# Batch 0's LoRA layer recast as a seven-product Winograd scheme and spread through batch 1's expert groups, with the whole schedule retuned

A Trainium2 kernel in Tile, reviewed for correctness before it was run.

## The reference

~~~python
import numpy as np
import jax
import jax.numpy as jnp
def _softmax(x, axis=-1):
    return jax.nn.softmax(x, axis=axis)
def _gelu(x):
    return jax.nn.gelu(x, approximate=True)
def _silu(x):
    return jax.nn.silu(x)
def _sigmoid(x):
    return jax.nn.sigmoid(x)
def _layernorm(x, axis=-1, eps=1e-05):
    m = jnp.mean(x, axis=axis, keepdims=True)
    v = jnp.var(x, axis=axis, keepdims=True)
    return (x - m) / jnp.sqrt(v + eps)
def _scatter_add(tgt, idx, src, axis=0):
    return tgt.at[idx].add(src)
def _segment_sum(src, seg, n):
    return jax.ops.segment_sum(src, seg, n)
kernel_name = 'mk_cond_resid_d2_seqx_r4_f39e4c'
def setup_inputs(seed: int=0):
    np.random.seed(seed)
    _w = jnp.asarray
    def _rec_inputs():
        import jax
        import jax.numpy as jnp
        _rk = jax.random.key(seed)
        x = 7.22e-05 + 1 * jax.random.normal(jax.random.fold_in(_rk, 1), (2, 1024, 256), jnp.float32)
        _lenS = 1024 - jax.random.randint(jax.random.fold_in(_rk, 7), (2,), 0, max(1, 1024 // 4) + 1, jnp.int32)
        _lenS2 = 1024 - jax.random.randint(jax.random.fold_in(_rk, 8), (2,), 0, max(1, 1024 // 4) + 1, jnp.int32)
        cond_8 = -0.104238 + 1.01173 * jax.random.normal(jax.random.fold_in(_rk, 11), (2, 8), jnp.float32)
        return (x, cond_8)
    x, cond_8 = _rec_inputs()
    def _L0_cond_setup():
        import jax, jax.numpy as jnp
        import numpy as np
        TOP_K = 2
        NUM_MOE_LAYERS = 12
        def _gemma_mlp(x, gate_w, up_w, down_w):
            g = jnp.einsum('bsh,hi->bsi', x, gate_w)
            u = jnp.einsum('bsh,hi->bsi', x, up_w)
            return jnp.einsum('bsi,ih->bsh', jax.nn.gelu(g, approximate=True) * u, down_w)
        key = jax.random.key(seed)
        ks = jax.random.split(key, 8)
        B, S, H, I, E = (32, 64, 256, 1024, 8)
        std = 0.02
        return {'x': jax.random.normal(ks[0], (B, S, H), jnp.float32), 'router_logits': jax.random.normal(ks[1], (B, E), jnp.float32), 'skill_gate': jax.random.normal(ks[2], (E, H, I), jnp.float32) * std, 'skill_up': jax.random.normal(ks[3], (E, H, I), jnp.float32) * std, 'skill_down': jax.random.normal(ks[4], (E, I, H), jnp.float32) * std, 'shared_gate': jax.random.normal(ks[5], (H, I), jnp.float32) * std, 'shared_up': jax.random.normal(ks[6], (H, I), jnp.float32) * std, 'shared_down': jax.random.normal(ks[7], (I, H), jnp.float32) * std}
    _L0_cond_all = _L0_cond_setup()
    _L0_cond_in = {k: v for k, v in _L0_cond_all.items() if k in ('skill_gate', 'skill_up', 'skill_down', 'shared_gate', 'shared_up', 'shared_down')}
    del _L0_cond_all
    def _L1_cond_setup():
        import jax, jax.numpy as jnp
        import numpy as np
        R = 16
        ALPHA = 32.0
        SCALING = ALPHA / R
        key = jax.random.key(seed)
        ks = jax.random.split(key, 6)
        B, T, C, O, E = (16, 375, 256, 256, 8)
        x = jax.random.normal(ks[0], (B, T, C), dtype=jnp.float32)
        w = jax.random.uniform(ks[1], (B, E), dtype=jnp.float32)
        W_base = jax.random.normal(ks[2], (O, C), dtype=jnp.float32) * 0.02
        b_base = jax.random.normal(ks[3], (O,), dtype=jnp.float32) * 0.02
        As = jax.random.normal(ks[4], (E, R, C), dtype=jnp.float32) * 0.02
        Bs = jax.random.normal(ks[5], (E, O, R), dtype=jnp.float32) * 0.02
        return {'x': x, 'w': w, 'W_base': W_base, 'b_base': b_base, 'As': As, 'Bs': Bs}
    _L1_cond_all = _L1_cond_setup()
    _L1_cond_in = {k: v for k, v in _L1_cond_all.items() if k in ('W_base', 'b_base', 'As', 'Bs')}
    del _L1_cond_all
    return {'x': x, 'cond_8': cond_8, 'L0_cond_skill_gate': _L0_cond_in['skill_gate'], 'L0_cond_skill_up': _L0_cond_in['skill_up'], 'L0_cond_skill_down': _L0_cond_in['skill_down'], 'L0_cond_shared_gate': _L0_cond_in['shared_gate'], 'L0_cond_shared_up': _L0_cond_in['shared_up'], 'L0_cond_shared_down': _L0_cond_in['shared_down'], 'L1_cond_W_base': _L1_cond_in['W_base'], 'L1_cond_b_base': _L1_cond_in['b_base'], 'L1_cond_As': _L1_cond_in['As'], 'L1_cond_Bs': _L1_cond_in['Bs']}
def reference(x, cond_8, L0_cond_skill_gate, L0_cond_skill_up, L0_cond_skill_down, L0_cond_shared_gate, L0_cond_shared_up, L0_cond_shared_down, L1_cond_W_base, L1_cond_b_base, L1_cond_As, L1_cond_Bs):
    import jax
    import jax.numpy as jnp
    def _L0_cond_ref(x, router_logits, skill_gate, skill_up, skill_down, shared_gate, shared_up, shared_down):
        import jax, jax.numpy as jnp
        import numpy as np
        TOP_K = 2
        NUM_MOE_LAYERS = 12
        def _gemma_mlp(x, gate_w, up_w, down_w):
            g = jnp.einsum('bsh,hi->bsi', x, gate_w)
            u = jnp.einsum('bsh,hi->bsi', x, up_w)
            return jnp.einsum('bsi,ih->bsh', jax.nn.gelu(g, approximate=True) * u, down_w)
        B = x.shape[0]
        E = skill_gate.shape[0]
        rw = jax.nn.softmax(router_logits.astype(jnp.float32), axis=-1)
        w, sel = jax.lax.top_k(rw, TOP_K)
        w = w / w.sum(axis=-1, keepdims=True)
        w = w.astype(x.dtype)
        scale = 1.0 / NUM_MOE_LAYERS
        w = scale * w + (1.0 - scale) * jax.lax.stop_gradient(w)
        dense_w = jnp.zeros((B, E), x.dtype).at[jnp.arange(B)[:, None], sel].add(w)
        def step(acc, params):
            g, u, d, we = params
            return (acc + we[:, None, None] * _gemma_mlp(x, g, u, d), None)
        out, _ = jax.lax.scan(step, jnp.zeros_like(x), (skill_gate, skill_up, skill_down, dense_w.T))
        out = out + _gemma_mlp(x, shared_gate, shared_up, shared_down)
        return out
    def _L1_cond_ref(x, w, W_base, b_base, As, Bs):
        import jax, jax.numpy as jnp
        import numpy as np
        R = 16
        ALPHA = 32.0
        SCALING = ALPHA / R
        out = jnp.einsum('btc,oc->bto', x, W_base) + b_base
        h = jnp.einsum('btc,erc->bter', x, As)
        lora = jnp.einsum('bter,eor,be->bto', h, Bs, w)
        return out + lora * SCALING
    x = x + _L0_cond_ref(x, cond_8, L0_cond_skill_gate, L0_cond_skill_up, L0_cond_skill_down, L0_cond_shared_gate, L0_cond_shared_up, L0_cond_shared_down)
    x = x + _L1_cond_ref(x, cond_8, L1_cond_W_base, L1_cond_b_base, L1_cond_As, L1_cond_Bs)
    return x
_drawn_inputs = setup_inputs
def setup_inputs(seed=0):
    import zlib
    import numpy as np
    out = dict(_drawn_inputs(seed))
    spreads = {}
    factors = {'L1_cond_b_base': 3.283}
    for name, (base, spread) in spreads.items():
        noise = np.random.default_rng([zlib.crc32(name.encode()), seed]).standard_normal(out[name].shape)
        drawn = base * np.exp(spread * noise) if base else spread * noise
        out[name] = jnp.asarray(drawn.astype(out[name].dtype))
    for name, factor in factors.items():
        out[name] = (out[name] * factor).astype(out[name].dtype)
    return out
~~~

## The kernel before

This version passed the check below.

~~~python
from contextlib import ExitStack
import concourse.bass as bass
import concourse.tile as tile
from concourse import mybir
from concourse._compat import with_exitstack
F32 = mybir.dt.float32
BF16 = mybir.dt.bfloat16
F32R = mybir.dt.float32r
U32 = mybir.dt.uint32
I32 = mybir.dt.int32
AF = mybir.ActivationFunctionType
ALU = mybir.AluOpType
P = 128
TB = 512
TOP_K = 2
SCALING = 2.0
PIECE = 2
REGULAR = {
    "P1g": -3.9, "P2g": -1.8, "P1u": -0.9, "S1": -0.9, "r1g": -0.8, "A hi": -0.3, "r1 added g": 0.9,
    "r1u": 1.1, "P6g": 2.7, "u2g": 2.7, "P6u": 4.6, "P2u": 5.0, "u2u": 6.0, "S2": 6.7, "P7g": 7.3, "S4": 7.3,
    "P5g": 7.6, "S3": 7.7, "A1 lo": 7.8, "load": 7.9, "u3g": 8.5, "P5g mix": 9.6, "P7u": 10.6,
    "r1 added u": 12.2, "P5u": 12.7, "P4g": 13.2, "u3 added g": 13.3, "gelu 00": 14.1, "act 00": 14.1,
    "u3u": 14.2, "S hi": 14.8, "P3g": 15.5, "P4u": 15.7, "S lo": 16.0, "gelu 11": 16.0, "gelu 10": 16.1,
    "hi 00": 17.0, "u3 added u": 17.8, "act 11": 18.0, "P3u": 18.1, "u2 added g": 18.1, "act 10": 18.4,
    "hi 11": 18.8, "down 00 0": 19.7, "u2 added u": 20.8, "gelu 01": 20.8, "lo 00": 21.2, "act 01": 23.3,
    "hi 10": 25.6, "lo 10": 25.6, "lo 11": 25.7, "down 00 1": 26.2, "hi 01": 28.6, "down 10 0": 29.0,
    "down 10 1": 31.1, "lo 01": 31.6, "A2 lo": 31.6, "D hi": 34.0, "down 11 0": 34.2, "down 11 1": 34.2,
    "down 01 0": 34.3, "D1 lo": 34.3, "down 01 1": 34.5, "D0 lo": 36.4,
}
MOVED = {
    33: -4.6, 40: 6.9, 59: -0.5, 75: -1.5, 87: -22.6, 100: 1.7, 101: 3.2, 190: 0.2, 1587: 10.8, 1599: 5.5,
    1605: 5.0,
}
WARM = 27
LEN = 22
class Ring:
    def __init__(self, pool, n, shape, dtype, name):
        self.tiles = [pool.tile(shape, dtype, name=f"{name}{i}", tag=f"{name}{i}") for i in range(n)]
        self.n = 0
    def next(self):
        self.n += 1
        return self.tiles[(self.n - 1) % len(self.tiles)]
@with_exitstack
def moe_then_lora(ctx: ExitStack, tc: tile.TileContext, x, cond, skill, shared, piece0, second, outT):
    nc = tc.nc
    B, T, NC, _, _ = x.shape
    E = cond.shape[1]
    C = NC * P
    G2 = 2 * P
    PW = 4 * G2 + PIECE * C
    NPC = skill.shape[0] // (E * P)
    assert NC == 2 and T == 2
    sb = ctx.enter_context(tc.tile_pool(name="sb", bufs=1))
    pp = ctx.enter_context(tc.tile_pool(name="pp", bufs=1, space=bass.MemoryType.PSUM))
    plan = []
    def at(t, f, *args):
        plan.append((round(t + MOVED.get(len(plan), 0), 1), len(plan), f, args))
    def reg(g, name, f, *args):
        at(g * LEN + REGULAR[name], f, *args)
    def const(shape, dtype, name):
        return sb.tile(shape, dtype, name=name, tag=name)
    raw_ring = Ring(sb, 3, [P, PW], F32, "w_raw")
    wa_ring = Ring(sb, 2, [P, 2, 3 * G2], F32R, "wa")
    sf = const([P, 4 * G2], F32, "sf")
    ws_ring = Ring(sb, 2, [P, 2, 4 * G2], F32R, "ws")
    wd_ring = Ring(sb, 2, [P, 2, PIECE * C], F32R, "wd")
    x_buf = Ring(sb, 12, [P, 2, TB], F32R, "x").tiles
    xr_ring = Ring(sb, 5, [P, TB], F32, "xr")
    ge_ring = Ring(sb, 3, [P, TB], F32, "ge")
    act_ring = Ring(sb, 3, [P, TB], F32, "act")
    acts_ring = Ring(sb, 7, [P, 2, TB], F32R, "acts")
    part = {(m, h): const([P, TB], F32, f"{m}_{'gu'[h]}") for m in ("r1", "u2", "u3") for h in (0, 1)}
    sum_ring = {h: Ring(sb, 2, [P, TB], F32, f"c_{'gu'[h]}") for h in (0, 1)}
    xa = {(b, t): const([P, NC, TB], F32, f"xa{b}{t}") if b < B - 1 else
          raw_ring.tiles[t][:, 0:NC * TB].rearrange("p (c n) -> p c n", c=NC)
          for b in range(B) for t in range(T)}
    bank = {(m, h): pp.tile([P, TB], F32, name=f"ps_{m}{'gu'[h]}", tag=f"{m}{h}")
            for m in "ad" for h in (0, 1)}
    y = [[pp.tile([P, TB], F32, name=f"y{t}{c}", tag=f"y{t}{c}") for c in range(NC)] for t in range(T)]
    logits = const([P, B, E], F32, "logits")
    row = const([P, NPC], I32, "row")
    top = const([P, B, 8], F32, "top")
    gap = const([P, B], F32, "gap")
    ex = const([P, B], F32, "ex")
    sel = const([P, B, 8], U32, "sel")
    idx = const([P, B, TOP_K, NPC], I32, "idx")
    den = const([P, B], F32, "den")
    gate_w = const([P, TOP_K, B], F32, "gate_w")
    def router_load():
        nc.sync.dma_start(out=logits, in_=bass.AP(cond.tensor, 0, [[0, P], [E, B], [1, E]]))
        nc.gpsimd.iota(row, pattern=[[1, NPC]], base=0, channel_multiplier=NPC)
    def router():
        for b in range(B):
            nc.vector.max(out=top[:, b, :], in_=logits[:, b, :])
        nc.vector.tensor_tensor(gap, top[:, :, 1], top[:, :, 0], ALU.subtract)
        for b in range(B):
            nc.vector.max_index(out=sel[:, b, :], in_max=top[:, b, :], in_values=logits[:, b, :])
        for b in range(B):
            nc.vector.scalar_tensor_tensor(
                idx[:, b], sel[:, b, 0:TOP_K].unsqueeze(2).to_broadcast([P, TOP_K, NPC]), float(P * NPC),
                row.unsqueeze(1).to_broadcast([P, TOP_K, NPC]), ALU.mult, ALU.add,
            )
    def gate_exp():
        nc.scalar.activation(ex, gap, AF.Exp)
    def gate_weights():
        nc.vector.tensor_scalar(den, ex, 1.0, None, ALU.add)
        nc.vector.reciprocal(gate_w[:, 0, :], den)
        nc.vector.tensor_tensor(gate_w[:, 1, :], ex, gate_w[:, 0, :], ALU.mult)
    def gelu_table():
        nc.scalar.activation(den, nc.const_aps.tensor(0.0, [P, B], F32), AF.Gelu_apprx_tanh)
    def hi_of(pair, src, eng):
        (eng.copy if eng is nc.scalar else eng.tensor_copy)(pair[:, 0, :], src)
    def lo_of(pair, src, eng):
        eng.tensor_tensor(pair[:, 1, :], src, pair[:, 0, :].bitcast(F32), ALU.subtract)
    groups = [(b, s, q) for b in range(B) for s in range(1 + TOP_K) for q in range(NPC)]
    NG = len(groups)
    raw, wa, ws, wd = {}, {}, {}, {}
    blk_of = {"A11": 0, "A12": 1, "A22": 2, "A21": 3}
    def raw_block(g, name):
        i = blk_of[name]
        return raw[g][:, i * G2:(i + 1) * G2]
    def load_w(g):
        b, s, q = groups[g]
        raw[g] = raw_ring.next()
        if s == 0:
            nc.sync.dma_start(out=raw[g], in_=shared[q * P:(q + 1) * P, :])
        else:
            nc.gpsimd.indirect_dma_start(
                out=raw[g], out_offset=None, in_=skill,
                in_offset=bass.IndirectOffsetOnAxis(ap=idx[:, b, s - 1, q:q + 1], axis=0),
                bounds_check=E * P * NPC - 1,
            )
    def load_first(lo, hi):
        if 0 not in raw:
            raw[0] = raw_ring.next()
        nc.sync.dma_start(out=raw[0][:, lo:hi], in_=piece0[lo * P:hi * P].rearrange("(p c) -> p c", p=P))
    def ssum(i):
        return sf[:, i * G2:(i + 1) * G2]
    def weight_sum(g, i, eng):
        a, b, op = (
            (raw_block(g, "A21"), raw_block(g, "A22"), ALU.add),
            (ssum(0), raw_block(g, "A11"), ALU.subtract),
            (raw_block(g, "A11"), raw_block(g, "A21"), ALU.subtract),
            (raw_block(g, "A12"), ssum(1), ALU.subtract),
        )[i]
        eng.tensor_tensor(ssum(i), a, b, op)
    def split_wa(g, lo, hi, f, eng):
        if g not in wa:
            wa[g] = wa_ring.next()
        cols = slice(lo * G2, hi * G2)
        f(wa[g][:, :, cols], raw[g][:, lo * G2:hi * G2], eng)
    def split_a21(g, f, eng):
        if g not in ws:
            ws[g] = ws_ring.next()
        f(ws[g][:, :, 0:G2], raw_block(g, "A21"), eng)
    def split_ws(g, lo, hi, f, eng):
        if g not in ws:
            ws[g] = ws_ring.next()
        cols = slice(lo * G2, hi * G2)
        f(ws[g][:, :, cols], sf[:, cols], eng)
    def split_wd(g, lo, hi, f, eng):
        if g not in wd:
            wd[g] = wd_ring.next()
        f(wd[g][:, :, lo * C:hi * C], raw[g][:, 4 * G2 + lo * C:4 * G2 + hi * C], eng)
    xraw, xs = {}, {}
    halves = [bass.ts(n, TB // 2) for n in range(2)]
    def load_x(b, k, j, n=slice(0, TB)):
        if (b, k, j) not in xraw:
            xraw[b, k, j] = xr_ring.next()
        nc.sync.dma_start(out=xraw[b, k, j][:, n], in_=x[b, j, k][:, n])
    def x_sum(b, i, eng):
        if i == 3:
            xraw[b, "T3"] = xr_ring.next()
            eng.tensor_tensor(xraw[b, "T3"], xraw[b, 1, 1], xraw[b, 0, 1], ALU.subtract)
        elif i == 1:
            eng.tensor_tensor(xraw[b, 0, 0], xraw[b, 0, 1], xraw[b, 0, 0], ALU.subtract)
        elif i == 2:
            eng.tensor_tensor(xraw[b, 0, 1], xraw[b, 1, 1], xraw[b, 0, 0], ALU.subtract)
        else:
            eng.tensor_tensor(xraw[b, 0, 1], xraw[b, 1, 0], xraw[b, 0, 1], ALU.subtract)
    moving = {"P1": (0, 0), "P2": (1, 0), "B12": (0, 1), "P3": (1, 1), "P5": (0, 0), "P6": (0, 1),
              "P7": "T3", "P4": (0, 1)}
    x_at = [{"B12": 0, "P1": 1, "P2": 2, "P3": 3, "P6": 4, "P5": 5, "P7": 6, "P4": 7},
            {"P1": 8, "P2": 9, "P6": 10, "P5": 11, "P7": 0, "P4": 1, "P3": 2}]
    xa_at = [3, 7]
    def split_x(b, p, f, eng, n=slice(0, TB)):
        xs[b, p] = x_buf[x_at[b][p]]
        m = moving[p]
        f(xs[b, p][:, :, n], xraw[(b, m) if m == "T3" else (b, *m)][:, n], eng)
    stationary = {"P1": ("a", 0), "P2": ("a", 1), "P4": ("a", 2),
                  "P5": ("s", 0), "P6": ("s", 1), "P7": ("s", 2), "P3": ("s", 3)}
    def product(ps, terms, start=True):
        parts = [p for (lh, ll), (rh, rl) in terms for p in ((lh, rh), (ll, rh), (lh, rl))]
        for n, (l, r) in enumerate(parts):
            nc.tensor.matmul(ps, lhsT=l, rhs=r, start=(start and n == 0), stop=(n == len(parts) - 1),
                             skip_group_check=True)
    def block_product(g, h, p, ps, start):
        kind, i = stationary[p]
        w = (wa if kind == "a" else ws)[g]
        o = i * G2 + h * P
        x = xs[groups[g][0], p]
        product(bank[ps, h], [((w[:, 0, o:o + P], w[:, 1, o:o + P]), (x[:, 0, :], x[:, 1, :]))], start)
    plain_bank = {(ij, h): bank[m, h] for ij, m in (((0, 0), "a"), ((1, 0), "d"), ((1, 1), "d")) for h in (0, 1)}
    plain_bank.update({((0, 1), h): y[1][h] for h in (0, 1)})
    def plain_product(g, ij, k, cols=slice(0, TB)):
        i, j = ij
        w, o = ((wa[g], 0), (wa[g], 1), (ws[g], 0), (wa[g], 2))[2 * i + k]
        x = xs[groups[g][0], (("P1", "B12"), ("P2", "P3"))[k][j]]
        for n, (wp, xp) in enumerate(((0, 0), (1, 0), (0, 1))):
            for h in (0, 1):
                c = o * G2 + h * P
                nc.tensor.matmul(plain_bank[ij, h][:, cols], lhsT=w[:, wp, c:c + P], rhs=x[:, xp, cols],
                                 start=(k == 0 and n == 0 and cols.start == 0), stop=(n == 2),
                                 skip_group_check=True)
    def keep(m, h):
        nc.scalar.copy(part[m, h], bank["a", h])
    sums, ge, act, acts = {}, {}, {}, {}
    def add_part(g, h, ij, m):
        sums[g, h, ij] = sum_ring[h].next()
        nc.vector.tensor_tensor(sums[g, h, ij], bank["d", h], part[m, h], ALU.add)
    def result(g, h, ij):
        if g == 0:
            return plain_bank[ij, h]
        return bank["a", h] if ij == (1, 0) else sums[g, h, ij]
    def gelu(g, ij):
        ge[g, ij] = ge_ring.next()
        nc.scalar.activation(ge[g, ij], result(g, 0, ij), AF.Gelu_apprx_tanh)
    def times_up(g, ij):
        b, s, q = groups[g]
        act[g, ij] = act_ring.next()
        if s == 0:
            nc.vector.tensor_tensor(act[g, ij], ge[g, ij], result(g, 1, ij), ALU.mult)
        else:
            nc.vector.scalar_tensor_tensor(
                act[g, ij], ge[g, ij], gate_w[:, s - 1, b:b + 1], result(g, 1, ij), ALU.mult, ALU.mult
            )
    def act_hi(g, ij):
        acts[g, ij] = acts_ring.next()
        hi_of(acts[g, ij], act[g, ij], nc.scalar)
    def act_lo(g, ij):
        lo_of(acts[g, ij], act[g, ij], nc.vector)
    def down(g, ij, half):
        b, s, q = groups[g]
        i, j = ij
        first = s == 0 and q == 0 and ij in ((0, 0), (1, 1) if g else (0, 1))
        last = s == TOP_K and q == NPC - 1 and ij in ((1, 0), (0, 1))
        a, w = acts[g, ij], wd[g]
        parts = [(n, c) for n in range(3) for c in range(NC)]
        for n, c in parts[:3] if half == 0 else parts[3:]:
            wp, ap = ((0, 0), (1, 0), (0, 1))[n]
            o = i * C + c * P
            nc.tensor.matmul(y[j][c], lhsT=w[:, wp, o:o + P], rhs=a[:, ap, :],
                             start=first and n == 0, stop=last and n == 2, skip_group_check=True)
    lora = {}
    lin = const([P, (2 + NC) * C + B + NC], F32, "lora_in")
    As_sb, BsT_sb, wbT_sb = lin[:, 0:C], lin[:, C:2 * C], lin[:, 2 * C:(2 + NC) * C]
    mix, bias_sb = lin[:, (2 + NC) * C:(2 + NC) * C + B], lin[:, (2 + NC) * C + B:]
    lora_A = const([P, 2, C], F32R, "lora_A")
    lora_B = const([P, 2, C], F32R, "lora_B")
    sbf = const([P, C], F32, "sbf")
    wef = const([P, NC * C], F32, "wef")
    def load_lora():
        nc.sync.dma_start(out=lin, in_=second)
    def weff_scale(b):
        nc.gpsimd.tensor_scalar(sbf, BsT_sb, mix[:, b:b + 1], SCALING, ALU.mult, ALU.mult)
    def weff_mix(b, ps):
        for c in range(NC):
            parts = ((0, 0), (0, 1), (1, 0))
            for n, (l, r) in enumerate(parts):
                nc.tensor.matmul(ps[:, c * C:(c + 1) * C], lhsT=lora_A[:, l, c * P:(c + 1) * P],
                                 rhs=lora_B[:, r, :], start=(c == 0 and n == 0), stop=(n == 2),
                                 skip_group_check=True)
    def weff_keep(ps):
        nc.scalar.copy(wef, ps)
    def weff_add():
        nc.gpsimd.tensor_tensor(wef, wef, wbT_sb, ALU.add)
    def weff_split(b, f, eng):
        if ("W", b) not in lora:
            lora["W", b] = const([P, 2, NC * C], F32R, f"lora_W{b}")
        f(lora["W", b], wef, eng)
    xres, xas = {}, {}
    def load_res(b, t, c):
        xres[b, t, c] = xr_ring.next()
        nc.sync.dma_start(out=xres[b, t, c], in_=x[b, t, c])
    def finish_y(b, t, c):
        nc.vector.tensor_tensor(xa[b, t][:, c, :], y[t][c], xres[b, t, c], ALU.add)
    def split_xa(b, t, c, f, eng):
        xas[b, t, c] = x_buf[xa_at[b] + NC * t + c]
        f(xas[b, t, c], xa[b, t][:, c, :], eng)
    free_banks = [bank[m, h] for m in "ad" for h in (0, 1)]
    outs = {}
    def second_layer(b, t, oc, n=slice(0, TB)):
        o = outs[b, t, oc] = free_banks[(2 * t + oc) % 4]
        W = lora["W", b]
        terms = []
        for c in range(NC):
            w = slice(c * C + oc * P, c * C + (oc + 1) * P)
            x = xas[b, t, c]
            terms.append(((W[:, 0, w], W[:, 1, w]), (x[:, 0, n], x[:, 1, n])))
        product(o[:, n], terms)
    stores = [sf[:, i * TB:(i + 1) * TB] for i in range(NC)] + [
        part[m, h] for m in ("u3", "u2") for h in (0, 1)] + ge_ring.tiles[:2]
    def store(b, t, oc, n=slice(0, TB)):
        r = stores[(b * T + t) * NC + oc][:, n]
        nc.vector.scalar_tensor_tensor(r, outs[b, t, oc][:, n], bias_sb[:, oc:oc + 1],
                                       xa[b, t][:, oc, n], ALU.add, ALU.add)
        if (b, t) != (0, 0):
            nc.sync.dma_start(out=outT[b, t, oc][:, n], in_=r)
        elif oc == NC - 1:
            nc.sync.dma_start(out=outT[b, t].rearrange("c p n -> p c n"),
                              in_=sf.rearrange("p (c n) -> p c n", c=NC))
    def warm_up():
        ones = nc.const_aps.tensor(1.0, [P, P], BF16)
        for _ in range(WARM):
            nc.tensor.matmul(y[0][0][:, 0:P], lhsT=ones, rhs=ones, start=True, stop=True)
    V, A, G = nc.vector, nc.scalar, nc.gpsimd
    at(-30, warm_up)
    at(-30, gelu_table)
    at(-30, load_first, 0, G2)
    at(-29.9, load_x, 0, 0, 0, halves[0])
    at(-29.8, load_first, 3 * G2, 4 * G2)
    at(-29.6, load_first, G2, 2 * G2)
    at(-29.5, load_x, 0, 1, 0)
    at(-29.4, load_first, 2 * G2, 3 * G2)
    at(-29.7, load_x, 0, 0, 1)
    at(-29.3, load_x, 0, 1, 1)
    at(-29.25, load_first, 4 * G2, PW)
    at(-29.2, load_w, 1)
    at(-29.1, router_load)
    at(17, load_w, 2)
    at(40, load_lora)
    at(-1.0, split_wa, 0, 0, 1, hi_of, A)
    at(-0.9, split_wa, 0, 0, 1, lo_of, V)
    at(-1.0, split_x, 0, "P1", hi_of, V, halves[0])
    at(-0.8, split_x, 0, "P1", lo_of, V, halves[0])
    at(0.0, split_a21, 0, hi_of, A)
    at(0.1, split_a21, 0, lo_of, V)
    at(0.7, split_wa, 0, 1, 2, hi_of, A)
    at(0.8, split_wa, 0, 1, 2, lo_of, V)
    at(0.9, split_x, 0, "P2", hi_of, V)
    at(1.0, split_x, 0, "P2", lo_of, V)
    at(1.2, split_wa, 0, 2, 3, hi_of, A)
    at(1.3, split_wa, 0, 2, 3, lo_of, V)
    at(0.5, split_x, 0, "B12", hi_of, V)
    at(0.6, split_x, 0, "B12", lo_of, V)
    at(7.5, split_x, 0, "P3", hi_of, A)
    at(9.5, split_x, 0, "P3", lo_of, V)
    at(9.6, split_wd, 0, 0, 2, hi_of, A)
    at(10.5, split_wd, 0, 0, 2, lo_of, V)
    at(11.0, x_sum, 0, 1, V)
    at(26.0, router)
    at(2 * LEN + 4.0, gate_exp)
    at(2 * LEN + 4.1, gelu_table)
    at(2 * LEN + 8.5, gate_weights)
    at(13.0, x_sum, 0, 2, V)
    at(14.0, split_x, 0, "P6", hi_of, A)
    at(14.5, split_x, 0, "P6", lo_of, V)
    at(15.0, split_x, 0, "P5", hi_of, A)
    at(15.5, split_x, 0, "P5", lo_of, V)
    at(8.0, x_sum, 0, 3, V)
    at(22.0, split_x, 0, "P7", hi_of, A)
    at(23.0, split_x, 0, "P7", lo_of, G)
    at(25.0, x_sum, 0, 4, G)
    at(27.5, split_x, 0, "P4", hi_of, A)
    at(28.5, split_x, 0, "P4", lo_of, G)
    for n, ij in enumerate(((0, 0), (1, 0), (0, 1), (1, 1))):
        t = (6, 8, 10, 16)[n]
        for k in range(2):
            at(((2, 6), (4, 8), (5, 10), (16, 18))[n][k], plain_product, 0, ij, k,
               *((halves[0],) if n == k == 0 else ()))
        at(t + 4.1, gelu, 0, ij)
        at(t + 5.1, times_up, 0, ij)
        at(t + 6.1, act_hi, 0, ij)
        at(t + 7.0, act_lo, 0, ij)
        for half in range(2):
            at(((14, 15), (20, 21), (26, 31), (32, 35))[n][half], down, 0, ij, half)
    at(13.0, split_wa, 1, 0, 2, hi_of, A)
    at(13.5, split_wa, 1, 0, 2, lo_of, G)
    at(14.0, weight_sum, 1, 0, G)
    at(15.0, weight_sum, 1, 1, G)
    at(17.0, split_ws, 1, 0, 2, hi_of, A)
    at(18.0, split_ws, 1, 0, 2, lo_of, V)
    at(18.0, weight_sum, 1, 2, G)
    at(19.0, weight_sum, 1, 3, G)
    at(20.0, split_ws, 1, 2, 4, hi_of, A)
    at(20.2, split_ws, 1, 2, 4, lo_of, V)
    at(24.0, split_wa, 1, 2, 3, hi_of, A)
    at(24.1, split_wa, 1, 2, 3, lo_of, G)
    at(26.0, split_wd, 1, 0, 2, hi_of, A)
    at(27.0, split_wd, 1, 0, 2, lo_of, V)
    products = (
        ("P1", "a", True), ("P2", "d", True), ("P6", "a", False), ("P5", "d", True),
        ("P7", "a", False), ("P4", "a", False), ("P3", "d", False),
    )
    sum_of = {(0, 0): "r1", (1, 1): "u3", (0, 1): "u2"}
    blocks = ((0, 0), (1, 1), (1, 0), (0, 1))
    MIX_AT = {4 + b: b for b in range(B)}
    for g in range(1, NG):
        if g + 2 < NG:
            reg(g, "load", load_w, g + 2)
        if g + 1 < NG:
            for i in range(4):
                reg(g, f"S{i + 1}", weight_sum, g + 1, i, G)
            reg(g, "S hi", split_ws, g + 1, 0, 4, hi_of, A)
            reg(g, "S lo", split_ws, g + 1, 0, 4, lo_of, V)
            reg(g, "A hi", split_wa, g + 1, 0, 3, hi_of, A)
            reg(g, "A1 lo", split_wa, g + 1, 0, 2, lo_of, G)
            reg(g, "A2 lo", split_wa, g + 1, 2, 3, lo_of, G)
            reg(g, "D hi", split_wd, g + 1, 0, 2, hi_of, A)
            reg(g, "D0 lo", split_wd, g + 1, 0, 1, lo_of, G)
            reg(g, "D1 lo", split_wd, g + 1, 1, 2, lo_of, G)
        for h in range(2):
            hn = "gu"[h]
            for p, ps, start in products:
                reg(g, p + hn + (" mix" if p + hn == "P5g" and g in MIX_AT else ""), block_product, g, h, p, ps, start)
            for m in ("r1", "u2", "u3"):
                reg(g, m + hn, keep, m, h)
            for ij, m in sum_of.items():
                reg(g, f"{m} added {hn}", add_part, g, h, ij, m)
        for ij in blocks:
            n = "%d%d" % ij
            reg(g, "gelu " + n, gelu, g, ij)
            reg(g, "act " + n, times_up, g, ij)
            reg(g, "hi " + n, act_hi, g, ij)
            reg(g, "lo " + n, act_lo, g, ij)
            tail = g == NG - 1 and ij in ((1, 0), (0, 1))
            for half in range(2):
                if tail:
                    at(g * LEN + 100 + ij[1] * 10, down, g, ij, half)
                else:
                    reg(g, f"down {n} {half}", down, g, ij, half)
    at(3 * LEN + 7, hi_of, lora_A, As_sb, A)
    at(3 * LEN + 8, lo_of, lora_A, As_sb, G)
    for g, b in MIX_AT.items():
        t0 = g * LEN
        at(t0 - 8, weff_scale, b)
        at(t0 - 7, hi_of, lora_B, sbf, A)
        at(t0 - 6, lo_of, lora_B, sbf, G)
        at(t0 + 6.9, weff_mix, b, bank["d", 0])
        at(t0 + 8.4, weff_keep, bank["d", 0])
        at(t0 + 8.5, weff_add)
        at(t0 + 15, weff_split, b, hi_of, A)
        at(t0 + 15.5, weff_split, b, lo_of, G)
    for b in range(1, B):
        first = b * (1 + TOP_K) * NPC
        for n, (k, j) in enumerate(((0, 0), (1, 0), (0, 1), (1, 1))):
            at((first - 5) * LEN + 4 + n / 10, load_x, b, k, j)
        for d, t, p in ((4, 6, "P1"), (4, 14, "P2"), (3, 9, "P5"), (3, 17, "P6"), (2, 7, "P7"),
                        (1, 7, "P4"), (1, 15, "P3")):
            t += (first - d) * LEN
            at(t, split_x, b, p, hi_of, A)
            at(t + 1.2, split_x, b, p, lo_of, V)
        for d, t, i in ((4, 17, 3), (3, 7, 1), (3, 15, 2), (2, 15, 4)):
            at((first - d) * LEN + t, x_sum, b, i, V)
    for b in range(B):
        t0 = (b + 1) * (1 + TOP_K) * NPC * LEN
        for t in range(T):
            for c in range(NC):
                at(t0 - 10 + 11 * t + c / 10 if b < B - 1 else t0 - 12, load_res, b, t, c)
    for b in range(B - 1):
        t0 = (b + 1) * (1 + TOP_K) * NPC * LEN
        for t in range(T):
            for c in range(NC):
                at(t0 + (10.2, 14.2)[t] + c / 10, finish_y, b, t, c)
                at(t0 + (t + 1) * LEN + 8 + 8 * c, split_xa, b, t, c, hi_of, A)
                at(t0 + (t + 1) * LEN + 9 + 8 * c, split_xa, b, t, c, lo_of, V)
    t0, tt = NG * LEN, (NG - 1) * LEN
    b = B - 1
    for oc in range(NC):
        at(t0 + oc, second_layer, 0, 0, oc)
        at(t0 + 3 + oc, store, 0, 0, oc)
    for c in range(NC):
        at(tt + 101, finish_y, b, 0, c)
        at(tt + 101.1, split_xa, b, 0, c, hi_of, A)
        at(tt + 101.2, split_xa, b, 0, c, lo_of, V)
        at(tt + 111, finish_y, b, 1, c)
        at(tt + 111.1, split_xa, b, 1, c, hi_of, A)
        at(tt + 111.2, split_xa, b, 1, c, lo_of, V)
    for oc in range(NC):
        at(tt + 112, second_layer, 0, 1, oc)
        at(tt + 112.5, store, 0, 1, oc)
        at(tt + 120, second_layer, b, 0, oc)
        at(tt + 120.5, store, b, 0, oc)
    for n in range(2):
        for oc in range(NC):
            at(tt + 130 + n, second_layer, b, 1, oc, bass.ts(n, TB // 2))
            at(tt + 130.5 + n, store, b, 1, oc, bass.ts(n, TB // 2))
    at(-29.85, load_x, 0, 0, 0, halves[1])
    at(-0.6, split_x, 0, "P1", hi_of, V, halves[1])
    at(-0.5, split_x, 0, "P1", lo_of, V, halves[1])
    at(3, plain_product, 0, (0, 0), 0, halves[1])
    for _, _, f, args in sorted(plan, key=lambda e: e[:2]):
        f(*args)
    last = {}
    for ins in nc.cur_bb.bb.instructions:
        if ins.engine in last:
            tc.add_manual_dep(
                ins, last[ins.engine],
                mybir.DependencyInfo(mybir.DependencyClass.NoSync, mybir.DependencyReason.DATA),
                reason="order",
            )
        last[ins.engine] = ins.name
def kernel(x, cond_8, L0_cond_skill_gate, L0_cond_skill_up, L0_cond_skill_down,
           L0_cond_shared_gate, L0_cond_shared_up, L0_cond_shared_down,
           L1_cond_W_base, L1_cond_b_base, L1_cond_As, L1_cond_Bs):
    import numpy as np
    import concourse.bacc as bacc
    from concourse.bass_utils import run_bass_kernel_spmd
    B, S, C = x.shape
    E, _, I = L0_cond_skill_gate.shape
    NC, NI = C // P, I // P
    NPC = NI // PIECE
    def mlp(gate, up, down):
        a = np.stack([np.asarray(gate), np.asarray(up)], axis=1).reshape(-1, 2, NC, P, NPC, PIECE, P)
        a = a.transpose(0, 3, 4, 5, 2, 1, 6)
        blocks = [a[:, :, :, i, k].reshape(-1, P, NPC, 2 * P) for i, k in ((0, 0), (0, 1), (1, 1), (1, 0))]
        d = np.asarray(down).reshape(-1, NPC, PIECE, P, C).transpose(0, 3, 1, 2, 4)
        return np.concatenate([*blocks, d.reshape(-1, P, NPC, PIECE * C)], axis=3)
    T = S // TB
    shared = mlp(np.asarray(L0_cond_shared_gate)[None], np.asarray(L0_cond_shared_up)[None],
                 np.asarray(L0_cond_shared_down)[None])[0].transpose(1, 0, 2)
    G2 = 2 * P
    arrays = {
        "x": np.ascontiguousarray(np.asarray(x).reshape(B, T, TB, NC, P).transpose(0, 1, 3, 4, 2)),
        "cond": np.ascontiguousarray(cond_8),
        "skill": np.ascontiguousarray(
            mlp(L0_cond_skill_gate, L0_cond_skill_up, L0_cond_skill_down)
        ).reshape(E * P * NPC, -1),
        "shared": np.ascontiguousarray(shared).reshape(NPC * P, -1),
        "piece0": np.concatenate([shared[0, :, lo:hi].reshape(-1) for lo, hi in
                                 ((0, G2), (G2, 2 * G2), (2 * G2, 3 * G2), (3 * G2, 4 * G2), (4 * G2, shared.shape[2]))]),
        "second": np.ascontiguousarray(np.concatenate([
            np.asarray(L1_cond_As).reshape(P, C),
            np.asarray(L1_cond_Bs).transpose(0, 2, 1).reshape(P, C),
            np.asarray(L1_cond_W_base).T.reshape(NC, P, C).transpose(1, 0, 2).reshape(P, NC * C),
            np.repeat(np.asarray(cond_8).T, P // E, axis=0),
            np.asarray(L1_cond_b_base).reshape(NC, P).T,
        ], axis=1)),
    }
    nc = bacc.Bacc("TRN2", target_bir_lowering=False, num_devices=1)
    args = [
        nc.dram_tensor(f"in_{n}", a.shape, mybir.dt.from_np(a.dtype), kind="ExternalInput").ap()
        for n, a in arrays.items()
    ]
    args.append(nc.dram_tensor("outT", (B, T, NC, P, TB), F32, kind="ExternalOutput").ap())
    with tile.TileContext(nc) as tc:
        moe_then_lora(tc, *args)
    r = run_bass_kernel_spmd(nc, [{f"in_{n}": a for n, a in arrays.items()}], core_ids=[0])
    out = np.asarray(r.results[0]["outT"]).reshape(B, T, NC, P, TB)
    return np.ascontiguousarray(out.transpose(0, 1, 4, 2, 3)).reshape(B, S, C)
~~~

## The change

The second layer of batch 0 used to run as plain products after the last expert group's gate and up products. It now uses the same seven-product Winograd form as the expert layer, one product per group. Each product borrows bank `d1` between one group's last read and the next group's `P2u`. Weight sums go into dead columns of `lin`, and intermediates go through `xr_ring` and `x_buf[3..7]`. `REGULAR` and `MOVED` are retuned around the extra work, and the last group's down products move to the tail.

~~~diff
--- before.py
+++ after.py
@@ -15,22 +15,31 @@
 TOP_K = 2
 SCALING = 2.0
 PIECE = 2
 REGULAR = {
-    "P1g": -3.9, "P2g": -1.8, "P1u": -0.9, "S1": -0.9, "r1g": -0.8, "A hi": -0.3, "r1 added g": 0.9,
-    "r1u": 1.1, "P6g": 2.7, "u2g": 2.7, "P6u": 4.6, "P2u": 5.0, "u2u": 6.0, "S2": 6.7, "P7g": 7.3, "S4": 7.3,
-    "P5g": 7.6, "S3": 7.7, "A1 lo": 7.8, "load": 7.9, "u3g": 8.5, "P5g mix": 9.6, "P7u": 10.6,
-    "r1 added u": 12.2, "P5u": 12.7, "P4g": 13.2, "u3 added g": 13.3, "gelu 00": 14.1, "act 00": 14.1,
-    "u3u": 14.2, "S hi": 14.8, "P3g": 15.5, "P4u": 15.7, "S lo": 16.0, "gelu 11": 16.0, "gelu 10": 16.1,
-    "hi 00": 17.0, "u3 added u": 17.8, "act 11": 18.0, "P3u": 18.1, "u2 added g": 18.1, "act 10": 18.4,
-    "hi 11": 18.8, "down 00 0": 19.7, "u2 added u": 20.8, "gelu 01": 20.8, "lo 00": 21.2, "act 01": 23.3,
-    "hi 10": 25.6, "lo 10": 25.6, "lo 11": 25.7, "down 00 1": 26.2, "hi 01": 28.6, "down 10 0": 29.0,
-    "down 10 1": 31.1, "lo 01": 31.6, "A2 lo": 31.6, "D hi": 34.0, "down 11 0": 34.2, "down 11 1": 34.2,
-    "down 01 0": 34.3, "D1 lo": 34.3, "down 01 1": 34.5, "D0 lo": 36.4,
+    "P1g": -3.7, "S1": -1.3, "r1g": -0.3, "P2g": 0.0, "S2": 0.8, "P1u": 1.2, "A hi": 1.4, "P6g": 1.6,
+    "r1 added g": 1.9, "r1u": 2.2, "load": 3.4, "u2g": 3.8, "S4": 3.8, "P6u": 4.6, "P2u": 5.0, "P7g": 6.5,
+    "u2u": 6.6, "S3": 7.0, "P5g": 7.2, "u3g": 7.2, "gelu 00": 9.7, "P5g mix": 10.1, "r1 added u": 10.3,
+    "P7u": 10.5, "S hi": 10.6, "u3 added g": 11.6, "P5u": 12.0, "A1 lo": 12.1, "u3u": 12.9, "act 00": 13.5,
+    "P4g": 13.6, "gelu 11": 13.7, "S lo": 13.8, "P3g": 15.1, "u3 added u": 15.3, "gelu 10": 15.5,
+    "P4u": 17.0, "hi 00": 17.0, "act 11": 17.1, "P3u": 17.8, "u2 added g": 17.8, "act 10": 19.6,
+    "hi 11": 20.2, "u2 added u": 20.4, "down 00 0": 20.6, "lo 00": 21.2, "second layer": 22.0,
+    "gelu 01": 23.3, "second layer kept": 23.6, "act 01": 24.2, "down 00 1": 24.5, "hi 10": 26.0,
+    "lo 11": 28.2, "lo 10": 28.4, "hi 01": 28.7, "down 11 0": 29.4, "down 10 0": 30.1, "D hi": 30.4,
+    "lo 01": 30.8, "A2 lo": 32.5, "down 11 1": 33.6, "D1 lo": 37.8, "down 10 1": 38.6, "down 01 0": 39.1,
+    "D0 lo": 39.2, "down 01 1": 40.1,
 }
 MOVED = {
-    33: -4.6, 40: 6.9, 59: -0.5, 75: -1.5, 87: -22.6, 100: 1.7, 101: 3.2, 190: 0.2, 1587: 10.8, 1599: 5.5,
-    1605: 5.0,
+    24: 1.4, 33: -10.5, 53: 0.7, 78: 3.5, 87: -33.1, 92: 2.0, 97: 6.5, 99: 4.6, 100: 6.5, 101: 3.5,
+    111: -3.2, 120: -2.3, 121: -6.9, 124: 3.0, 128: -2.2, 129: -1.7, 133: 3.1, 134: 3.2, 149: 2.1, 151: -4.9,
+    158: -5.1, 161: -11.1, 166: 6.2, 173: -1.2, 179: -1.6, 180: 1.8, 185: -0.7, 190: 0.9, 196: 3.4,
+    224: -4.5, 229: -5.3, 230: -8.4, 232: -7.5, 257: -1.9, 259: 2.3, 292: -6.2, 306: 3.0, 354: -5.1,
+    355: -9.8, 359: -5.0, 366: -2.1, 407: 4.3, 420: -2.7, 421: -7.9, 437: -1.2, 447: -2.0, 448: 3.1,
+    488: 1.9, 536: 9.8, 546: 0.8, 780: -2.0, 781: -9.6, 786: -5.2, 787: -6.2, 793: -3.4, 794: -4.7, 798: 2.7,
+    813: -1.3, 858: -3.4, 863: -5.2, 870: 2.4, 875: 1.9, 888: -2.1, 891: -2.4, 903: 3.3, 914: -6.6, 977: 6.2,
+    990: -0.7, 1113: 7.3, 1146: 3.6, 1163: 6.9, 1170: -1.8, 1180: 0.8, 1198: 2.0, 1202: -4.4, 1203: 2.8,
+    1212: 1.1, 1473: 8.4, 1509: -3.1, 1542: 8.4, 1602: -11.8, 1620: 18.9, 1623: 4.0, 1635: 11.7, 1639: 8.0,
+    1646: -0.9, 1647: -0.7,
 }
 WARM = 27
 LEN = 22
 class Ring:
@@ -289,27 +298,84 @@
         f(xas[b, t, c], xa[b, t][:, c, :], eng)
     free_banks = [bank[m, h] for m in "ad" for h in (0, 1)]
     outs = {}
     def second_layer(b, t, oc, n=slice(0, TB)):
-        o = outs[b, t, oc] = free_banks[(2 * t + oc) % 4]
+        o = outs[b, t, oc] = free_banks[2 * t + oc]
         W = lora["W", b]
         terms = []
         for c in range(NC):
             w = slice(c * C + oc * P, c * C + (oc + 1) * P)
             x = xas[b, t, c]
             terms.append(((W[:, 0, w], W[:, 1, w]), (x[:, 0, n], x[:, 1, n])))
         product(o[:, n], terms)
-    stores = [sf[:, i * TB:(i + 1) * TB] for i in range(NC)] + [
-        part[m, h] for m in ("u3", "u2") for h in (0, 1)] + ge_ring.tiles[:2]
+    stores = [part[m, h] for m in ("u3", "u2") for h in (0, 1)] + ge_ring.tiles[:2]
     def store(b, t, oc, n=slice(0, TB)):
-        r = stores[(b * T + t) * NC + oc][:, n]
+        r = stores[t * NC + oc][:, n]
         nc.vector.scalar_tensor_tensor(r, outs[b, t, oc][:, n], bias_sb[:, oc:oc + 1],
                                        xa[b, t][:, oc, n], ALU.add, ALU.add)
-        if (b, t) != (0, 0):
-            nc.sync.dma_start(out=outT[b, t, oc][:, n], in_=r)
-        elif oc == NC - 1:
-            nc.sync.dma_start(out=outT[b, t].rearrange("c p n -> p c n"),
+        nc.sync.dma_start(out=outT[b, t, oc][:, n], in_=r)
+    lora_S = const([P, 2, 4 * P], F32R, "lora_S")
+    l_sums = lin[:, 0:4 * P]
+    l_bank = bank["d", 1]
+    l_order = ("P1", "P6", "P2", "P7", "P5", "P4", "P3")
+    l_in = {"P1": "B11", "P2": "B21", "P3": "B22", "P4": "T4", "P5": "T1", "P6": "T2", "P7": "T3"}
+    l_buf = {"B11": 3, "B21": 4, "T1": 5, "T2": 6, "T3": 7, "T4": 3, "B22": 4}
+    l_tile = {}
+    def l_block(i, k):
+        o = (k - 1) * C + (i - 1) * P
+        return slice(o, o + P)
+    def l_x(k, j):
+        return xa[0, j - 1][:, k - 1, :]
+    def l_weight_sum(i):
+        w = {ik: wef[:, l_block(*ik)] for ik in ((1, 1), (1, 2), (2, 1), (2, 2))}
+        S = [l_sums[:, n * P:(n + 1) * P] for n in range(4)]
+        a, b, op = ((w[2, 1], w[2, 2], ALU.add), (S[0], w[1, 1], ALU.subtract),
+                    (w[1, 1], w[2, 1], ALU.subtract), (w[1, 2], S[1], ALU.subtract))[i]
+        nc.gpsimd.tensor_tensor(S[i], a, b, op)
+    def l_split_sums(f, eng):
+        f(lora_S, l_sums, eng)
+    def l_sum(name, eng):
+        if name in ("T1", "T3"):
+            l_tile[name] = xr_ring.next()
+        o = l_tile["T3" if name == "T3" else "T1"]
+        a, b = {"T1": ((1, 2), (1, 1)), "T2": ((2, 2), None), "T3": ((2, 2), (1, 2)), "T4": ((2, 1), None)}[name]
+        eng.tensor_tensor(o, l_x(*a), l_x(*b) if b else o, ALU.subtract)
+    def l_split(name, f, eng):
+        raw_ = l_x(int(name[1]), int(name[2])) if name[0] == "B" else l_tile["T3" if name == "T3" else "T1"]
+        f(x_buf[l_buf[name]], raw_, eng)
+    def l_product(p):
+        W, o = {"P1": (lora["W", 0], l_block(1, 1)), "P2": (lora["W", 0], l_block(1, 2)),
+                "P4": (lora["W", 0], l_block(2, 2))}.get(p) or (
+                    lora_S, slice(*(("P5", "P6", "P7", "P3").index(p) * P + d for d in (0, P))))
+        r = x_buf[l_buf[l_in[p]]]
+        product(l_bank, [((W[:, 0, o], W[:, 1, o]), (r[:, 0, :], r[:, 1, :]))])
+    def l_out(t, oc, a, r):
+        o = sf[:, oc * TB:(oc + 1) * TB] if t else r
+        nc.vector.scalar_tensor_tensor(o, a, bias_sb[:, oc:oc + 1], r, ALU.add, ALU.add)
+        if not t:
+            nc.sync.dma_start(out=outT[0, t, oc], in_=o)
+        elif oc:
+            nc.sync.dma_start(out=outT[0, t].rearrange("c p n -> p c n"),
                               in_=sf.rearrange("p (c n) -> p c n", c=NC))
+    def l_keep(p):
+        L = l_tile
+        if p == "P1":
+            L["r1"] = xr_ring.next()
+            nc.scalar.copy(L["r1"], l_bank)
+        elif p in ("P6", "P7"):
+            m, k = {"P6": ("u2", "r1"), "P7": ("u3", "u2")}[p]
+            L[m] = xr_ring.next()
+            nc.vector.tensor_tensor(L[m], l_bank, L[k], ALU.add)
+        elif p == "P5":
+            nc.vector.tensor_tensor(L["r1"], l_bank, L["u3"], ALU.add)
+            nc.vector.tensor_tensor(L["u2"], l_bank, L["u2"], ALU.add)
+        else:
+            t, oc, m = {"P2": (0, 0, "r1"), "P4": (0, 1, "u3"), "P3": (1, 0, "u2")}[p]
+            l_out(t, oc, l_bank, L[m])
+    def l_residual(m, t, oc):
+        nc.gpsimd.tensor_tensor(l_tile[m], l_tile[m], xa[0, t][:, oc, :], ALU.add)
+    def l_last():
+        l_out(1, 1, l_x(2, 2), l_tile["r1"])
     def warm_up():
         ones = nc.const_aps.tensor(1.0, [P, P], BF16)
         for _ in range(WARM):
             nc.tensor.matmul(y[0][0][:, 0:P], lhsT=ones, rhs=ones, start=True, stop=True)
@@ -422,12 +488,11 @@
             reg(g, "gelu " + n, gelu, g, ij)
             reg(g, "act " + n, times_up, g, ij)
             reg(g, "hi " + n, act_hi, g, ij)
             reg(g, "lo " + n, act_lo, g, ij)
-            tail = g == NG - 1 and ij in ((1, 0), (0, 1))
             for half in range(2):
-                if tail:
-                    at(g * LEN + 100 + ij[1] * 10, down, g, ij, half)
+                if g == NG - 1:
+                    at(g * LEN + {(0, 0): 99, (1, 0): 100, (1, 1): 109, (0, 1): 110}[ij], down, g, ij, half)
                 else:
                     reg(g, f"down {n} {half}", down, g, ij, half)
     at(3 * LEN + 7, hi_of, lora_A, As_sb, A)
     at(3 * LEN + 8, lo_of, lora_A, As_sb, G)
@@ -461,25 +526,40 @@
         t0 = (b + 1) * (1 + TOP_K) * NPC * LEN
         for t in range(T):
             for c in range(NC):
                 at(t0 + (10.2, 14.2)[t] + c / 10, finish_y, b, t, c)
-                at(t0 + (t + 1) * LEN + 8 + 8 * c, split_xa, b, t, c, hi_of, A)
-                at(t0 + (t + 1) * LEN + 9 + 8 * c, split_xa, b, t, c, lo_of, V)
+    assert B == 2
+    first = (1 + TOP_K) * NPC + 1
+    at(4 * LEN + 10, l_weight_sum, 0)
+    at(4 * LEN + 10.1, l_weight_sum, 1)
+    at(4 * LEN + 15.6, l_weight_sum, 2)
+    at(4 * LEN + 15.7, l_weight_sum, 3)
+    at(5 * LEN + 18, l_split_sums, hi_of, A)
+    at(5 * LEN + 19, l_split_sums, lo_of, G)
+    for d, t, m in ((0, 5, "T1"), (0, 9, "T2"), (0, 13, "T4"), (1, 5, "T3")):
+        at((first + d) * LEN + t, l_sum, m, V)
+    for d, t, m in ((0, 2, "B11"), (0, 6, "T1"), (0, 10, "T2"), (1, 2, "T4"), (1, 6, "T3"), (1, 9, "B21"),
+                    (3, 2, "B22")):
+        at((first + d) * LEN + t, l_split, m, hi_of, A)
+        at((first + d) * LEN + t + 1, l_split, m, lo_of, V)
+    for n, p in enumerate(l_order):
+        d = n if p != "P3" else NG - 2 - first
+        reg(first + d, "second layer", l_product, p)
+        reg(first + d, "second layer kept", l_keep, p)
+    at((first + 2) * LEN + 2, l_residual, "r1", 0, 0)
+    at((first + 5) * LEN + 2, l_residual, "u3", 0, 1)
+    at((first + 5) * LEN + 3, l_residual, "u2", 1, 0)
+    at((NG - 2) * LEN + 21.2, l_last)
     t0, tt = NG * LEN, (NG - 1) * LEN
     b = B - 1
-    for oc in range(NC):
-        at(t0 + oc, second_layer, 0, 0, oc)
-        at(t0 + 3 + oc, store, 0, 0, oc)
     for c in range(NC):
         at(tt + 101, finish_y, b, 0, c)
         at(tt + 101.1, split_xa, b, 0, c, hi_of, A)
         at(tt + 101.2, split_xa, b, 0, c, lo_of, V)
         at(tt + 111, finish_y, b, 1, c)
         at(tt + 111.1, split_xa, b, 1, c, hi_of, A)
         at(tt + 111.2, split_xa, b, 1, c, lo_of, V)
     for oc in range(NC):
-        at(tt + 112, second_layer, 0, 1, oc)
-        at(tt + 112.5, store, 0, 1, oc)
         at(tt + 120, second_layer, b, 0, oc)
         at(tt + 120.5, store, b, 0, oc)
     for n in range(2):
         for oc in range(NC):
~~~

## The check

The check is the build for the chip, then a run in the instruction-level simulator with its race detector on. The run must end, and the outputs must be finite and agree with the reference within bounds. The ways it can end:

A. it passes
B. a data race: two accesses to the same memory (SBUF, PSUM or DRAM) that nothing orders, a PSUM bank conflict among them
C. a semaphore race: a wait that different increments can meet, or an increment or clear that is not ordered with a wait and can change what the wait sees
D. deadlock or hang: instructions wait on each other for ever, whether the build finds the cycle, the simulator stops, or the run times out
E. NaN or inf turns up in an output or on the way
F. wrong values: finite, but they differ from the reference by more than the check allows
G. a read of memory that was never written or still holds another tile's data, or an access out of bounds
H. the build refuses the kernel: no space, an operand or instruction that the hardware rules do not allow, or a check of the builder such as low-precision accumulation
I. the chip stops the program with an error

## The review, before the run

Each ring tile is one fixed tile, so the sorted plan decides every dependency. Tile derives waits from trace order, and the manual edges follow it too, so no cycle can form. The main risk is a retuned time that places a read before its write or after an overwrite. `MOVED` is keyed by plan position, so positions were counted: group g starts at 95+63(g-1), group 23 at 1480, `lora_A` at 1530, `finish_y` of batch 0 at 1578.

**Batch 0 accumulators.** `finish_y` runs at 274.2/274.3 (t=0) and 278.2/278.3 (t=1). Regular times would put group 11's `down 10 1` at 280.6 and `down 01 1` at 282.1, too late. Entries 780, 781, 786 and 787 move those downs to 270.1, 271.0, 275.9 and 275.9. `down 11 1` is at 275.6. Batch 1 restarts `y` at 284.6 and 293.4. Safe.

**Bank `d1`.** `u2 added u` at 20.4, product at 22.0, keep at 23.6, next `P2u` at 27.0. No `MOVED` entry breaks this in groups 13–18 or 22. In group 18, `u3 added u` (18.1) precedes `P3u` (19.8), and `u2 added u` follows at 20.4.

**Algebra.** T1=B12−B11, T2=B22−T1, T3=B22−B12 and T4=B21−T2, so P4 is added. The four weight sums match `l_block`. `l_keep` gives P1+P2, U3+P4, U2+P5+P3 and U3+P5, each with its own residual and bias. `l_residual` on `r1` (350.9) follows U2's read (331.6). `u3` gets its residual at 398, after 397.6 read it.

**`lin` reuse.** Sums 0 and 1 (98, 98.1) overwrite `As_sb`, last read at 74. Sums 2 and 3 (103.6, 103.7) overwrite `BsT_sb`, last read by `weff_scale(1)` at 102. `wef` is complete at 96.5 and is next overwritten at 118.4. `lora_B` lo moves to 112.4, before the mix at 116.9.

**`xr_ring`.** Allocations 10–13 are residuals, then T1→4, r1→0, T3→1, u2→2, u3→3. The residuals at 516 take 4, 0, 1, 2. T4 was split by 311, `l_last` reads r1 at 509.2, T3 was split by 315, and u2 is read at 507.6. Safe.

**`x_buf`.** B11 in slot 3 is read at 308, and T4 lands at 310. B21 in slot 4 is read at 352, and B22 lands at 354. Batch 1 uses 0–2 and 8–11. The final split takes 7–10 long after their readers.

**`sf` as output staging.** The last `S lo` is at 497.8. The halves are written at 507.6 and 509.2. `l_last` issues the store, and entry 1623 moves it from 505.2 to after P3's keep.

**Retuned group order.** All four PSUM chains keep product, keep, next product. The `c_`, `ge`, `act`, `acts`, `wa`, `ws`, `wd` and raw rings were checked at their reuse distances. The closest case is group 2's `A1 lo` at 62.3, tied with group 3's `P1g`; the lower index wins and is the writer. Group 13's `act10` at 22.9 precedes `P1u` at 23.2.

**Tail.** Downs at 99/100 and 109/110 precede `finish_y` at 101 and 111. The delayed split (122.9) precedes its product (130). For `oc`=1 the second half's `start` now precedes the first half's store. By the Trainium skill's "PSUM — Partial Sum Buffer", that clears bits and leaves data, and the first half is already complete.

**Space.** Summing tiles gives about 208,320 bytes per partition before, plus 4,096 for `lora_S`: about 212,416. "SBUF — State Buffer" in the Trainium skill puts the usable size near 208 KiB, or 212,992 bytes. It fits with roughly 570 bytes left for constants. This deserves the least trust.

**Hardware rules and numerics.** GpSimd touches only SBUF, and no Vector op takes two PSUM inputs. The hi/lo splits match code that already passed. Winograd adds only a little rounding.

A 87%, B 2%, C 1%, D 1%, E 1%, F 3%, G 1%, H 4%, I 0%.

Forecast: A

## The result

The version passed the check. It also gave the right result on a Trainium2 chip.

## Which parts matter

Each of these was run through the same check:

- the change without its part at lines 293 to 293 (from `o = outs[b, t, oc] = free_banks[(2 * t + oc) % 4]`) of the kernel before: passed the check

## Why

The version passed the check and gave the right result on a Trainium2 chip. `sorted(plan, key=lambda e: e[:2])` fixes the trace order, Tile derives its waits from that order, and the manual dependencies follow it. The question is therefore whether each read comes after its write and before the next overwrite. Times below are counted from the code.

**Bank `d1`.** `l_bank = bank["d", 1]` is borrowed between "u2 added u" (20.4) and the next group's "P2u" (27.0). The product is at 22.0 and `l_keep` at 23.6.
- Of the groups that lend the bank, group 18 is the tightest. Entry 1203 moves "u3 added u" to 18.1, past the regular "P3u" at 17.8. Entry 1198 moves that P3 to 19.8, and entry 1212 moves "act 11" to 18.2.
- Without 1198, P3 would accumulate into the bank before U3 was read. Without 1212, `result` would look up a `sums` key not yet set.

**`sf` as staging.** For `t` = 1, `l_out` writes one half of `sf` per call, and the call with `oc` set stores the whole tile.
- P3's keep writes the first half at 507.6. Entry 1623 moves `l_last` from 505.2 to 509.2.
- Without that entry, the store would come before the first half was written and would send old weight sums. The last weight-sum read, "S lo", is at 497.8.

**Batch 0's `y`.** `finish_y` reads at 274.2 and 278.2.
- Entries 780, 781, 786 and 787 pull group 11's last downs to 270.1, 271.0, 275.9 and 275.9. At regular times three of the four would trail their `finish_y`, and the sum would miss terms.
- The move of `down 10 0` to 270.1 precedes "lo 10" at 270.4. It is safe because `parts[:3]` reads only the high plane of `acts`. The second half, at 271.0, needs the low plane.

**`wa` tie.** Group 2's "A1 lo" and group 3's "P1g" both land on 62.3. `round(..., 1)` makes the tie exact, and index 166 sorts before 234, so the writer comes first. A move of 6.3 instead of 6.2 would multiply by stale low parts. Whether the bounds would catch that is not shown.

**Shared tiles.**
- In `xr_ring` the new tiles take T1→4, r1→0, T3→1, u2→2, u3→3. Batch 1's residuals at 516 take 4, 0, 1, 2, after the last reads at 507.6 and 509.2.
- In `x_buf`, slot 3 is read as B11 at 308 and rewritten at 310. Slot 4 is read as B21 at 352 and rewritten at 354.
- In `lin`, sums 2 and 3 are written at 103.6 and 103.7, after `weff_scale` read `BsT_sb` at 102. They read `wef` before it is overwritten at 118.4.

**Algebra.** `l_keep` yields P1+P2, U3+P4, U2+P5+P3 and U3+P5. `l_residual` on r1 (350.9) comes after U2 read the bare r1 (331.6) and before P2's keep (353.6). Adding it before 331.6 would put the residual into U2 and all that follows from it.

**Run with a part left out.** Restoring `% 4` in `second_layer` passed. `2 * t + oc` is at most 3, so that edit changes nothing.

The slips named here were not run. The evidence does not settle how much SBUF is left, how close the result is to the bounds, or whether the kernel got faster.

## On a chip

The chip run was right, so little stays open for this version. A simulator pass alone would leave open whether real PSUM bits behave as modelled: the Trainium skill's "PSUM — Partial Sum Buffer" says they persist from earlier kernels. In the code, the first matmul into each bank has `start`. The groups that begin without it on their own columns (the second half of the first `plain_product`, and `c` = 1 in `weff_mix`) follow a `start` in the same bank that cleared their bits, so they do not rely on what earlier kernels left.

## The review in hindsight

The forecast was right. What decided it was counting plan positions ("group g starts at 95+63(g-1)") so that each `MOVED` key could be tied to an operation. That turned 780, 781, 786, 787, 1198, 1203 and 1623 into checkable times.

Group 18's check named `u3 added u`, `P3u` and `u2 added u` but left out "act 11". Its regular time of 17.1 is earlier than the sum it reads at 18.1. Entry 1212 closes this, and the review did not show that it had looked.

The move of `down 10 0` ahead of "lo 10" was likewise not mentioned. The split of `parts` in `down` shows why it is harmless.

Space was named the least trusted place. The build accepted it, but the review's byte total is neither confirmed nor refuted.

## What to carry to other kernels

When a schedule is a table of times keyed by position, first count which operation each key names after the edit, then compare each moved operation with its producers, its consumers, the last read of what it overwrites and the next writer of each buffer it touches. Check moves that depend on each other together: here a later read held only because the next accumulation and the consumer moved as well. When a tile or bank is borrowed, write down its last old read, first new write, last new read and next old write as four numbers.
